# A change to a kernel

A Trainium2 kernel in Tile for eight cores. Each change is traced through the code before it is run; then its result is given, and at the end why.

## The inputs

From the reference program:

~~~python
kernel_name = 'mk_adaln_d1_jaxref_r8_02c83b'
~~~

The reference program's inputs, by name, type and shape, before any split over the cores:

~~~text
L0_attn_x: bfloat16 [2, 512, 512]
L0_attn_wq: bfloat16 [512, 4096]
L0_attn_wk: bfloat16 [512, 1024]
L0_attn_wv: bfloat16 [512, 1024]
L0_attn_wo: bfloat16 [4096, 512]
L0_ffn_w12: bfloat16 [1024, 512]
L0_ffn_b12: bfloat16 [1024]
L0_ffn_w3: bfloat16 [512, 512]
L0_ffn_b3: bfloat16 [512]
L0_c: bfloat16 [2, 512]
L0_wmod: bfloat16 [512, 3072]
~~~

## The kernel

This version passes the check below.

~~~python
from contextlib import ExitStack
import numpy as np
import ml_dtypes
import concourse.bass as bass
import concourse.tile as tile
from concourse import mybir
from concourse.libnrt import (
    CoreAddress,
    get_dma_mask_from_physical,
    logical_to_physical_core_id,
)
BF = mybir.dt.bfloat16
F32 = mybir.dt.float32
ACT = mybir.ActivationFunctionType
OP = mybir.AluOpType
AX = mybir.AxisListType
ENG = mybir.EngineType
GROUP = ("core_b", "hbm")
ORDER = """
K0@0 K1@1 rawK0 gb m2K0 Q0@2 m1K0 rawK1 m2K1 Q3@0 m1K1 rawQ0 g1Q0 m2Q0 Q1@1 rawQ3 m2Q3 da0 Q2@2 m1Q3 rawQ1 db0 m2Q1
da2 Q7@0 m1Q1 rawQ2 db2 m2Q2 Q6@1 m1Q2 rawQ7 da1 m2Q7 S020@0 db1 Q4@2 rawQ6 tt020 g1Q7 m2Q6 ex020 m1Q6 S013@1 S023@2
S033@0 tt013 rawQ4 da4 Q5@0 tt023 ex013 db4 tt033 ex023 g1Q4 S032@1 m2Q4 S030@2 rawQ5 tt032 V3@1 ex033 g1Q5 S031@0
m2Q5 S012@1 tt030 V0@2 ve3 ex032 tt031 da3 S132@2 ex030 V2@0 rp032 db3 tt132 S022@0 ex031 pn032 tt012 S133@2 tt022
S021@1 pn033 ve0 ex132 rp030 tt021 S010@0 V1@1 pn030 tt010 ex022 tt133 pn031 S110@1 S130@0 ve2 rp022 ex021 tt110
S131@2 go Xtr pn022 T030@0 tt130 ve1 ex133 pn023 S121@1 rp020 tt131 S111@0 T031@1 pn020 ex130 tt111 S011@2 M@2 pn021
rp132 te030 ex131 pn132 te031 ex111 S112@0 T020@0 pn133 rp130 tt011 ex010 T021@1 tt112 pn131 W03@0 ex110 tt121 Ma
pn130 te021 ex012 rp110 te020 S113@2 S100@0 ex011 pn110 T131@1 rp012 pn111 tt113 oe03 T130@0 rp010 te131 pn013 Mag
S120@1 ex112 pn012 S123@2 te130 W02@1 ex113 pn010 tt123 pn011 ex121 W13@0 rp112 tt100 pn112 tt120 ex123 pn113 rc121 Mb
S101@2 oe02 S122@0 Msg S103@1 pn121 T010@1 Mm oe13 T110@0 tt101 ex120 Mtr tt103 tt122 S001@2 S102@1 O3@2 ex103 rc123
rc120 te010 pn123 ex122 tt001 pn120 ex100 rc103 rc122 te110 ex101 pn122 ex001 rc100 rc101 tt102 S000@0 pn103 S002@2
T120@1 tt000 ex102 pn100 rc001 tt002 W11@1 pn101 ex000 rc102 te120 pn001 ex002 S003@1 T121@0 pn102 oe11 W01@0 tt003
rc002 te121 ex003 pn002 T100@1 rc000 W12@1 oe01 pn000 rc003 te100 pn003 W10@0 oe12 T000@0 O1@0 oe10 te000 pm3 snd3 G1
W00@1 G4 O2@0 oe00 G3 G0 G2 pm1 O0a@2 pm2 snd1 snd2 O0b@1 pm0 snd0 pm0b snd0b
"""
SWAP_BY_DMA = ('K0', 'K1', 'Q0', 'Q1', 'Q2', 'Q3', 'Q4', 'Q5', 'Q6', 'Q7')
NT = 512
HD = 128
def input_shard_spec():
    return {
        "L0_attn_x": ("core_a", None, None),
        "L0_attn_wq": (None, GROUP),
        "L0_attn_wk": (None, GROUP),
        "L0_attn_wv": (None, GROUP),
        "L0_attn_wo": (GROUP, None),
        "L0_c": ("core_a", None),
        "L0_ffn_w12": (("core_a", "core_b", "hbm"), None),
        "L0_ffn_w3": (("core_a", "core_b", "hbm"), None),
    }
def _rope_tables():
    theta, factor, hi_ff, lo_ff, orig = 500000.0, 8.0, 4.0, 1.0, 1024
    inv = 1.0 / theta ** (np.arange(0, HD, 2, dtype=np.float64) / HD)
    wavelen = 2.0 * np.pi / inv
    low_wl, high_wl = orig / lo_ff, orig / hi_ff
    smooth = (orig / wavelen - lo_ff) / (hi_ff - lo_ff)
    scaled = np.where(wavelen > low_wl, inv / factor, inv)
    mid = (wavelen <= low_wl) & (wavelen >= high_wl)
    scaled = np.where(mid, (1 - smooth) * inv / factor + smooth * inv, scaled).astype(np.float32)
    freqs = np.arange(NT, dtype=np.float32)[:, None] * scaled[None, :]
    cos, sin = np.cos(freqs).T, np.sin(freqs).T
    cos_t = np.concatenate([cos, cos], axis=0)
    sin_t = np.concatenate([sin, -sin], axis=0)
    return cos_t.astype(ml_dtypes.bfloat16), sin_t.astype(ml_dtypes.bfloat16)
def kernel(tc, ins, outs):
    nc = tc.nc
    x_d = ins["L0_attn_x"]
    wq_d, wk_d, wv_d, wo_d = (ins["L0_attn_w" + n] for n in "qkvo")
    w12_d, b12_d, w3_d, b3_d = (ins["L0_ffn_" + n] for n in ("w12", "b12", "w3", "b3"))
    c_d, wmod_d = ins["L0_c"], ins["L0_wmod"]
    out_d = outs[0]
    pid = nc.sync.partition_id()
    cos_np, sin_np = _rope_tables()
    eye = np.eye(128, dtype=ml_dtypes.bfloat16)
    tri = np.where(np.tril(np.ones((128, 128), dtype=bool)), 0.0, -1e30).astype(ml_dtypes.bfloat16)
    ca_np = np.concatenate([eye, np.roll(eye, 64, axis=1)], axis=1)
    cb_np = np.concatenate([cos_np, sin_np, tri], axis=1)
    ca_d = nc.inline_tensor(ca_np, name="consts_a")
    cb_d = nc.inline_tensor(cb_np, name="consts_b")
    with ExitStack() as st:
        cp = st.enter_context(tc.sbuf_pool(name="const", bufs=1))
        wp = st.enter_context(tc.sbuf_pool(name="work", bufs=3))
        psum = st.enter_context(tc.psum_pool(name="psum", bufs=1))
        early = ExitStack()
        ep = early.enter_context(tc.sbuf_pool(name="prologue", bufs=1))
        early.enter_context(tc.manual_schedule(engines={ENG.PE, ENG.SP, ENG.DVE, ENG.Activation, ENG.Pool}))
        def bank(kind, slot, name):
            if kind == "t":
                return psum.tile([128, 1024], BF, name=name, tag=f"t{slot}")
            return psum.tile([128, 512], F32, name=name, tag=f"{kind}{slot}")
        wz = cp.tile([128, 512], BF, name="wz")
        nc.vector.memset(wz[:], 0.0)
        def warm(n, slot):
            t = bank("s", slot, "warm")
            for _ in range(n):
                nc.tensor.matmul(t[:], lhsT=wz[:, 0:128], rhs=wz[:], start=True, stop=True)
        c_sb = cp.tile([128, 4], BF, name="c_sb")
        nc.gpsimd.dma_start(out=c_sb[:], in_=c_d[0].rearrange("(p k) -> p k", k=4))
        x_sb = ep.tile([128, 4, 512], BF, name="x_sb")
        for t, q in ((0, nc.sync), (1, nc.scalar), (2, nc.sync), (3, nc.sync)):
            q.dma_start(out=x_sb[:, t, :], in_=x_d[0][t * 128 : (t + 1) * 128, :])
        consts_a = cp.tile([128, 256], BF, name="consts_a")
        nc.scalar.dma_start(out=consts_a[:], in_=ca_d[:, :])
        ident, perm = consts_a[:, 0:128], consts_a[:, 128:256]
        wmod = ep.tile([128, 4, 1024], BF, name="wmod")
        wmod_v = wmod_d.rearrange("(p k) n -> p k n", k=4)
        for j, q in ((0, nc.sync), (1, nc.scalar)):
            q.dma_start(out=wmod[:, :, j * 512 : (j + 1) * 512], in_=wmod_v[:, :, j * 512 : (j + 1) * 512])
        w12_sb = ep.tile([128, 512], BF, name="w12_sb")
        nc.sync.dma_start(out=w12_sb[:], in_=w12_d[:, :])
        w3_sb = ep.tile([64, 512], BF, name="w3_sb")
        nc.sync.dma_start(out=w3_sb[:], in_=w3_d[:, :])
        wk = cp.tile([128, 4, 256], BF, name="wk")
        nc.sync.dma_start(out=wk[:], in_=wk_d.rearrange("(k p) n -> p k n", p=128))
        cs = cp.tile([128, 1024], BF, name="cs")
        nc.sync.dma_start(out=cs[:], in_=cb_d[:, 0:1024])
        cos_t, sin_t = cs[:, 0:512], cs[:, 512:1024]
        wq = [cp.tile([128, 4, 512], BF, name=f"wq{j}") for j in range(2)]
        wq_v = wq_d.rearrange("(k p) n -> p k n", p=128)
        nc.sync.dma_start(out=wq[0][:], in_=wq_v[:, :, 0:512])
        mask = cp.tile([128, 512], BF, name="mask")
        nc.gpsimd.memset(mask[:, 0:384], 0.0)
        nc.sync.dma_start(out=mask[:, 384:512], in_=cb_d[:, 1024:1152])
        wv = cp.tile([128, 4, 256], BF, name="wv")
        nc.sync.dma_start(out=wv[:], in_=wv_d.rearrange("(k p) n -> p k n", p=128))
        nc.sync.dma_start(out=wq[1][:], in_=wq_v[:, :, 512:1024])
        blk = pid % 4
        wmb = cp.tile([128, 4, 4, 128], BF, name="wmb")
        wo = cp.tile([128, 8, 512], BF, name="wo")
        b12 = cp.tile([128, 1024], BF, name="b12")
        nc.gpsimd.memset(b12[:], 0.0)
        b3 = cp.tile([128, 512], BF, name="b3")
        xm = cp.tile([128, 512], BF, name="xm")
        def load_gate_weights():
            nc.gpsimd.memset(wmb[0:1, 0, 0, 0:1], 0.0)
            for j, sec in enumerate((2, 5, 3, 4)):
                nc.sync.dma_start(out=wmb[:, :, j, :], in_=wmod_v[:, :, bass.ds(blk * 128 + sec * 512, 128)])
        def load_output_weights():
            nc.gpsimd.memset(wo[0:1, 0, 0:1], 0.0)
            nc.sync.dma_start(out=wo[:], in_=wo_d.rearrange("(h p) n -> p h n", p=128))
            nc.sync.dma_start(out=b12[0:1, :], in_=b12_d[:].unsqueeze(0))
            nc.sync.dma_start(out=b3[:], in_=b3_d[:].unsqueeze(0).broadcast_to([128, 512]))
            nc.sync.dma_start(out=xm[:], in_=x_d[0][bass.ds(blk * 128, 128), :])
        halves = cp.tile([128, 4], F32, name="halves")
        nc.gpsimd.memset(halves[:], -0.5)
        ones = cp.tile([128, 128], BF, name="ones")
        nc.gpsimd.memset(ones[:], 1.0)
        mean = cp.tile([128, 128], BF, name="mean")
        nc.gpsimd.memset(mean[:], 1.0 / 128)
        gath = [cp.tile([128, 2, 3, 256], BF, name=f"gath{p}") for p in range(2)]
        gath4 = cp.tile([128, 512], BF, name="gath4")
        stats = cp.tile([128, 4, 6], F32, name="stats")
        mv = cp.tile([128, 4, 2], F32, name="mv")
        rstd = cp.tile([128, 4], F32, name="rstd")
        xh = ep.tile([128, 4, 512], BF, name="xh")
        th = cp.tile([128, 4], F32, name="th")
        ch = cp.tile([128, 4], F32, name="ch")
        sc = cp.tile([128, 4], BF, name="sc")
        scb = cp.tile([128, 4, 128], BF, name="scb")
        mod1 = cp.tile([128, 8], F32, name="mod1")
        def rstd_pair(t0, between):
            for t in (t0, t0 + 1):
                nc.vector.bn_aggr(mv[:, t, :], stats[:, t, :])
            between()
            nc.vector.tensor_scalar(rstd[:, t0 : t0 + 2], mv[:, t0 : t0 + 2, 1], 1e-5, None, OP.add)
            nc.gpsimd.tensor_tensor(rstd[:, t0 : t0 + 2], rstd[:, t0 : t0 + 2], halves[:, 0:2], OP.pow)
        def normalize(t):
            nc.vector.tensor_scalar(xh[:, t, :], x_sb[:, t, :], mv[:, t, 0:1], rstd[:, t : t + 1], OP.subtract, OP.mult)
        mod_ps = {}
        def mod_cols(slot, base):
            t = mod_ps[slot] = bank("mm", slot // 4, "mod_ps")
            for j in range(4):
                for k in range(4):
                    nc.tensor.matmul(
                        t[:, j : j + 1],
                        lhsT=wmod[:, k, base + j * 128 : base + (j + 1) * 128],
                        rhs=sc[:, k : k + 1],
                        start=(k == 0),
                        stop=(k == 3),
                    )
        pts = [bank("t", j, "hT_ps") for j in range(2)]
        def transpose_x(t):
            for k in range(4):
                nc.tensor.transpose(
                    pts[k // 2][:, (k % 2) * 512 + t * 128 : (k % 2) * 512 + (t + 1) * 128], xh[:, t, k * 128 : (k + 1) * 128], ident
                )
        warm(14, 0)
        nc.vector.bn_stats(stats[:, 0, :], x_sb[:, 0, :])
        nc.vector.bn_stats(stats[:, 1, :], x_sb[:, 1, :])
        nc.vector.bn_stats(stats[:, 2, :], x_sb[:, 2, :])
        nc.scalar.activation(out=th[:], in_=c_sb[:], func=ACT.Tanh, scale=0.5)
        rstd_pair(0, lambda: nc.vector.tensor_scalar(ch[:], c_sb[:], 0.5, None, OP.mult))
        nc.vector.bn_stats(stats[:, 3, :], x_sb[:, 3, :])
        rstd_pair(2, lambda: nc.vector.scalar_tensor_tensor(sc[:], th[:], 1.0, ch[:], OP.add, OP.mult))
        nc.scalar.activation(out=scb[:], in_=sc[:].unsqueeze(2).broadcast_to([128, 4, 128]), func=ACT.Copy)
        for t in range(4):
            normalize(t)
        transpose_x(0)
        mod_cols(4, 512)
        for t in (1, 2, 3):
            transpose_x(t)
        mod_cols(0, 0)
        nc.vector.tensor_scalar(mod1[:, 4:8], mod_ps[4][:, 0:4], 1.0, None, OP.add)
        nc.vector.tensor_copy(out=mod1[:, 0:4], in_=mod_ps[0][:, 0:4])
        hT = [cp.tile([128, 512], BF, name=f"hT{k}") for k in range(4)]
        for k in range(4):
            src = pts[k // 2][:, (k % 2) * 512 : (k % 2 + 1) * 512]
            if k < 2:
                nc.vector.tensor_scalar(hT[k][:], src, mod1[:, 4 + k : 5 + k], mod1[:, k : k + 1], OP.mult, OP.add)
            else:
                nc.scalar.activation(out=hT[k][:], in_=src, func=ACT.Identity, scale=mod1[:, 4 + k : 5 + k], bias=mod1[:, k : k + 1])
        mine_w = cp.tile([128, 768], BF, name="mine_w")
        wt_bank = bank("mm", 2, "wT_ps")[:].bitcast(BF)
        wt_ps = [wt_bank[:, 0:512], wt_bank[:, 512:1024]]
        for k in range(4):
            nc.tensor.transpose(wt_ps[0][:, k * 128 : (k + 1) * 128], w12_sb[:, k * 128 : (k + 1) * 128], ident)
        for k in range(4):
            nc.tensor.transpose(wt_ps[1][:, k * 64 : (k + 1) * 64], w3_sb[:, k * 128 : (k + 1) * 128], ident[0:64, 0:64])
        nc.vector.tensor_copy(out=mine_w[:, 0:512], in_=wt_ps[0])
        nc.vector.tensor_scalar(mine_w[:, 512:768], wt_ps[1][:, 0:256], 0.5, None, OP.mult)
        early.close()
        lp = st.enter_context(tc.sbuf_pool(name="late", bufs=1))
        st.enter_context(tc.manual_schedule(engines={ENG.PE, ENG.SP, ENG.DVE, ENG.Activation, ENG.Pool}))
        pairs = (("K0", "Q0"), ("Q1", "Q2"), ("K1", "Q3"), ("Q4", "Q5"), ("Q6", "Q7"))
        qk = cp.tile([128, 10, 512], BF, name="qk")
        slot_of = {h: 2 * g + j for g, pair in enumerate(pairs) for j, h in enumerate(pair)}
        qT = [qk[:, slot_of[f"Q{h}"], :] for h in range(8)]
        kT = [qk[:, slot_of[f"K{h}"], :] for h in range(2)]
        v_sb = [cp.tile([128, 256], BF, name=f"v{t}") for t in range(4)]
        op = {}
        live = {}
        def define(name):
            def wrap(fn):
                op[name] = fn
                return fn
            return wrap
        m2_pair = {}
        def swap_add(g, a, b):
            nc.gpsimd.dma_start(out=qk[a : a + 64, 2 * g : 2 * g + 2, :], in_=m2_pair[g][b : b + 64, :, :], accum_op=OP.add)
        for g in range(5):
            op[f"da{g}"] = lambda g=g: swap_add(g, 0, 64)
            op[f"db{g}"] = lambda g=g: swap_add(g, 64, 0)
        def head(h, dst, w, col, scale):
            @define(h)
            def _(slot):
                acc = live["acc" + h] = bank("mm", slot, "qk_ps")
                for k in (0, 2, 1, 3):
                    nc.tensor.matmul(acc[:], lhsT=w[:, k, col : col + 128], rhs=hT[k][:], start=(k == 0), stop=(k == 3))
            @define("raw" + h)
            def _():
                raw = live["raw" + h] = wp.tile([128, 512], BF, name="raw", tag="raw", bufs=4)
                nc.scalar.activation(out=raw[:], in_=live["acc" + h][:], func=ACT.Copy, scale=scale)
            def times_cos(eng):
                m1 = dst
                if h not in SWAP_BY_DMA:
                    m1 = live["m1" + h] = wp.tile([128, 512], BF, name="m1", tag="m1", bufs=4)
                eng.tensor_tensor(m1[:], live["raw" + h][:], cos_t, OP.mult)
            op["m1" + h] = lambda: times_cos(nc.vector)
            op["g1" + h] = lambda: times_cos(nc.gpsimd)
            @define("m2" + h)
            def _():
                g, j = divmod(slot_of[h], 2)
                if g not in m2_pair:
                    m2_pair[g] = wp.tile([128, 2, 512], BF, name="m2", tag="m2", bufs=3)
                live["m2" + h] = m2_pair[g][:, j, :]
                nc.vector.tensor_mul(live["m2" + h], live["raw" + h][:], sin_t)
            @define("F" + h)
            def _(slot):
                r = live["r" + h] = bank("mm", slot, "rope_ps")
                nc.tensor.matmul(r[:], lhsT=ident, rhs=live["m1" + h][:], start=True, stop=False)
                nc.tensor.matmul(r[:], lhsT=perm, rhs=live["m2" + h], start=False, stop=True)
            @define("re" + h)
            def _():
                nc.scalar.activation(out=dst[:], in_=live["r" + h][:], func=ACT.Copy)
        for kv in range(2):
            head(f"K{kv}", kT[kv], wk, kv * 128, HD ** -0.5)
        for h in range(8):
            head(f"Q{h}", qT[h], wq[h // 4], (h % 4) * 128, 1.0)
        def v_block(t):
            @define(f"V{t}")
            def _(slot):
                acc = live[f"V{t}"] = bank("mm", slot, "v_ps")
                for k in range(4):
                    nc.tensor.matmul(
                        acc[:, 0:256], lhsT=hT[k][:, t * 128 : (t + 1) * 128], rhs=wv[:, k, :], start=(k == 0), stop=(k == 3)
                    )
            @define(f"ve{t}")
            def _():
                nc.scalar.activation(out=v_sb[t][:], in_=live[f"V{t}"][:, 0:256], func=ACT.Copy)
        for t in range(4):
            v_block(t)
        oT = {}
        def scores(kv, i, hh):
            n = (i + 1) * 128
            key = f"{kv}{i}{hh}"
            pair, col = f"{kv}{i}{hh // 2}", slice(hh % 2, hh % 2 + 1)
            @define("S" + key)
            def _(slot):
                s = live["s" + key] = bank("s", slot, "s_ps")
                nc.tensor.matmul(s[:, 0:n], lhsT=qT[kv * 4 + hh][:, i * 128 : n], rhs=kT[kv][:, 0:n], start=True, stop=True)
            @define("tt" + key)
            def _():
                sm = live["sm" + key] = wp.tile([128, n], F32, name="sm", tag=f"sm{i}", bufs=(8, 6, 4, 3)[i])
                nm = live["nm" + key] = wp.tile([128, 1], F32, name="nm", tag="nm", bufs=32)
                nc.vector.tensor_tensor_reduce(
                    out=sm[:],
                    in0=live["s" + key][:, 0:n],
                    in1=mask[:, 512 - n : 512],
                    scale=-1.0,
                    scalar=3e38,
                    op0=OP.add,
                    op1=OP.min,
                    accum_out=nm[:],
                )
            @define("ex" + key)
            def _():
                p = live["p" + key] = wp.tile([128, n], BF, name="p", tag=f"p{i}", bufs=8)
                if "ssum" + pair not in live:
                    live["ssum" + pair] = wp.tile([128, 2], F32, name="ssum", tag="ssum", bufs=16)
                nc.scalar.activation(
                    out=p[:], in_=live["sm" + key][:], func=ACT.Exp, bias=live["nm" + key][:], scale=-1.0, accum_out=live["ssum" + pair][:, col]
                )
            def recip(cols):
                if "rs" + pair not in live:
                    live["rs" + pair] = wp.tile([128, 2], F32, name="rs", tag="rs", bufs=16)
                nc.vector.reciprocal(live["rs" + pair][:, cols], live["ssum" + pair][:, cols])
            op["rc" + key] = lambda: recip(col)
            op["rp" + key] = lambda: recip(slice(0, 2))
            @define("pn" + key)
            def _():
                q = live["pn" + key] = wp.tile([128, n], BF, name="pn", tag=f"pn{i}", bufs=8)
                nc.gpsimd.tensor_scalar(q[:], live["p" + key][:], live["rs" + pair][:, col], 1.0, OP.mult, OP.mult)
        def turn(kv, i, g):
            key = f"{kv}{i}{g}"
            m = min(2, i + 1 - 2 * g)
            @define("T" + key)
            def _(slot):
                pt = live["pt" + key] = bank("t", slot, "pT_ps")
                for j in range(m):
                    c0 = (2 * g + j) * 128
                    for hh in range(4):
                        nc.tensor.transpose(
                            pt[:, j * 512 + hh * 128 : j * 512 + (hh + 1) * 128], live[f"pn{kv}{i}{hh}"][:, c0 : c0 + 128], ident
                        )
            def evacuate(on_act):
                pT = live["pT" + key] = wp.tile([128, m * 512], BF, name="pT", tag=f"pT{m}", bufs=4)
                if on_act:
                    nc.scalar.activation(out=pT[:], in_=live["pt" + key][:, 0 : m * 512], func=ACT.Copy)
                else:
                    nc.vector.tensor_copy(out=pT[:], in_=live["pt" + key][:, 0 : m * 512])
            op["te" + key] = lambda: evacuate(False)
            op["ta" + key] = lambda: evacuate(True)
        def weigh(kv, i):
            @define(f"W{kv}{i}")
            def _(slot):
                acc = live[f"o{kv}{i}"] = bank("mm", slot, "o_ps")
                for j in range(i + 1):
                    pT = live[f"pT{kv}{i}{j // 2}"]
                    off = (j % 2) * 512
                    nc.tensor.matmul(
                        acc[:], lhsT=v_sb[j][:, kv * 128 : (kv + 1) * 128], rhs=pT[:, off : off + 512], start=(j == 0), stop=(j == i)
                    )
            @define(f"oe{kv}{i}")
            def _():
                o = oT[kv, i] = wq[kv][:, i, :]
                nc.scalar.activation(out=o, in_=live[f"o{kv}{i}"][:], func=ACT.Copy)
        for kv in range(2):
            for i in range(4):
                for hh in range(4):
                    scores(kv, i, hh)
                for g in range((i + 2) // 2):
                    turn(kv, i, g)
                weigh(kv, i)
        recv = [cp.tile([128, 4, 256], BF, name=f"recv{h}") for h in range(2)]
        wT = cp.tile([128, 8, 768], BF, name="wT")
        gall = cp.tile([128, 8, 512], BF, name="gall")
        cc = st.enter_context(
            tc.collective(replica_groups=[list(range(8))], shared_outs=[recv[0][:], recv[1][:], *(g[:] for g in gath), gath4[:], wT[:], gall[:]], sems=9)
        )
        sem_w, sem_m, sem_r0, sem_r1, *sems_y = cc.sems
        @define("Xtr")
        def _():
            cc.remote_dma_broadcast_einops(wT[:], mine_w[:], remote_sem=sem_w, repeat="R p f -> S p R f")
            cc.wait_inc(sem_w, 16, acquire=[wT[:]])
        gm = lp.tile([128, 4, 512], BF, name="gm")
        mine_g = cp.tile([128, 512], BF, name="mine_g")
        sgn = cp.tile([128, 256], F32, name="sgn")
        mag = cp.tile([128, 256], F32, name="mag")
        @define("M")
        def _(slot):
            g_ps = live["M"] = bank("mm", slot, "g_ps")
            for k in range(4):
                nc.tensor.matmul(g_ps[:], lhsT=scb[:, k, :], rhs=wmb[:, k, :, :], start=(k == 0), stop=(k == 3))
        op["gb"] = load_gate_weights
        op["go"] = load_output_weights
        op["Msg"] = lambda: nc.vector.tensor_scalar(sgn[:], live["M"][:, 0:256], 0.0, 0.5, OP.is_ge, OP.subtract)
        op["Ma"] = lambda: nc.scalar.activation(out=mine_g[:, 256:384], in_=live["M"][:, 256:384], func=ACT.Copy)
        op["Mb"] = lambda: nc.vector.tensor_scalar(mine_g[:, 384:512], live["M"][:, 384:512], 1.0, None, OP.add)
        op["Mag"] = lambda: nc.scalar.activation(out=mag[:], in_=live["M"][:, 0:256], func=ACT.Abs, scale=2.0)
        op["Mm"] = lambda: nc.vector.scalar_tensor_tensor(mine_g[:, 0:256], mag[:], 0.5, sgn[:], OP.max, OP.mult)
        @define("Mtr")
        def _():
            cc.remote_dma_broadcast_einops(gall[:], mine_g[:], remote_sem=sem_m, repeat="R p f -> S p R f")
            cc.wait_inc(sem_m, 16, acquire=[gall[:]])
            nc.sync.dma_start(out=gm[:], in_=gall[:].rearrange("p (b r) n -> p b r n", b=2)[:, bass.ds(pid // 4, 1), :, :])
        def send(arm, to, out_ap, in_ap, sem):
            me = arm.logical % 8
            phys = logical_to_physical_core_id(arm.logical - me + to, arm.node_id_4)
            dst = CoreAddress.from_physical(phys)
            cc.remote_dma(
                out_ap,
                in_ap,
                remote_sem=sem,
                pid=dst.pnc,
                routing_id=dst.rid,
                dma_engine_mask=get_dma_mask_from_physical(arm.pa.phys, phys),
            )
        def project_out(i, name, c0, w, kind):
            part = live[f"part{i}"]
            @define("O" + name)
            def _(slot):
                acc = live["O" + name] = bank(kind, slot, "pj_ps")
                for kv in range(2):
                    for h in range(4):
                        nc.tensor.matmul(
                            acc[:, 0:w],
                            lhsT=oT[kv, i][:, h * 128 : (h + 1) * 128],
                            rhs=wo[:, kv * 4 + h, c0 : c0 + w],
                            start=(kv == 0 and h == 0),
                            stop=(kv == 1 and h == 3),
                        )
        def gate_and_send(i, name, src, c0, w):
            part = live[f"part{i}"]
            @define("pm" + name)
            def _():
                nc.vector.tensor_mul(
                    part[:, c0 : c0 + w].rearrange("p (s n) -> p s n", n=128),
                    live["O" + src][:, 0:w].rearrange("p (s n) -> p s n", n=128),
                    gm[:, c0 // 128 : (c0 + w) // 128, 0:128],
                )
            @define("snd" + name)
            def _():
                for arm in tc.SwitchCoreId([ENG.Pool], n=128):
                    me = arm.logical % 8
                    for p in range(c0 // 256, (c0 + w) // 256):
                        send(arm, (me & 4) | i, recv[p][:, me % 4, :], part[:, p * 256 : (p + 1) * 256], (sem_r0, sem_r1)[p])
        for i in range(4):
            live[f"part{i}"] = lp.tile([128, 512], BF, name=f"part{i}")
        for i in range(1, 4):
            project_out(i, str(i), 0, 512, "mm" if i > 1 else "s")
            gate_and_send(i, str(i), str(i), 0, 512)
        project_out(0, "0a", 0, 256, "s")
        project_out(0, "0b", 256, 256, "s")
        gate_and_send(0, "0", "0a", 0, 256)
        gate_and_send(0, "0b", "0b", 256, 256)
        V = nc.vector
        gb3 = lp.tile([128, 512], F32, name="gb3")
        w3g = lp.tile([128, 4, 8, 64], BF, name="w3g")
        gb = gm[:, :, 128:256]
        def fold_gate(m):
            nc.vector.tensor_tensor(
                w3g[:, m, :, :].rearrange("p (s r) n -> p s r n", s=4),
                wT[:, :, 512 + m * 64 : 512 + (m + 1) * 64].rearrange("p (s r) n -> p s r n", s=4),
                gb.rearrange("p s (r n) -> p s r n", r=2),
                OP.mult,
            )
        op["G0"] = lambda: V.tensor_tensor(gb3[:].rearrange("p (s n) -> p s n", s=4), gb, b3[:].rearrange("p (s n) -> p s n", s=4), OP.mult)
        for m in range(4):
            op[f"G{m + 1}"] = lambda m=m: fold_gate(m)
        for tok in ORDER.split():
            name, _, slots = tok.partition("@")
            op[name](*slots)
        x1 = [bank("mm", q, "rs_ps") for q in (2, 1)]
        uv = [bank("mm", 0, "f_ps")]
        filler = bank("s", 0, "filler")
        uv += [bank("s", q, "f_ps") for q in (2, 1)]
        pt = [bank("t", q, "h2_ps")[:].bitcast(F32) for q in range(2)]
        uv.append(filler)
        def bias(q):
            for m in range(2):
                r = q * 2 + m
                nc.tensor.matmul(uv[q][:, m * 128 : (m + 1) * 128], lhsT=b12[:, r * 128 : (r + 1) * 128], rhs=ones[:], start=(m == 0), stop=False)
        for p in range(2):
            nc.tensor.matmul(x1[p][:, 0:256], lhsT=ident, rhs=xm[:, p * 256 : (p + 1) * 256], start=True, stop=False)
        for p in range(2):
            cc.wait_inc((sem_r0, sem_r1)[p], 64, acquire=[recv[p][:]])
            for s in range(4):
                nc.tensor.matmul(x1[p][:, 0:256], lhsT=ident, rhs=recv[p][:, s, :], start=False, stop=(s == 3))
        for q in range(4):
            bias(q)
        for p in range(2):
            for j in range(2):
                nc.tensor.matmul(
                    pt[p][:, j * 128 : (j + 1) * 128], lhsT=gm[:, 2 * p + j, 256:384], rhs=mean[:], start=(j == 0), stop=False
                )
        for _ in range(10):
            nc.tensor.matmul(uv[3][:, 0:256], lhsT=wz[:, 0:128], rhs=wz[:, 0:256], start=False, stop=False)
        stats2 = lp.tile([128, 2, 6], F32, name="stats2")
        mv2 = cp.tile([128, 2], F32, name="mv2")
        rstd2 = cp.tile([128, 1], F32, name="rstd2")
        for p in range(2):
            nc.vector.bn_stats(stats2[:, p, :], x1[p][:, 0:256])
        nc.vector.bn_aggr(mv2[:], stats2[:])
        nc.vector.tensor_scalar(rstd2[:], mv2[:, 1:2], 1e-5, None, OP.add)
        nc.gpsimd.tensor_tensor(rstd2[:], rstd2[:], halves[:, 0:1], OP.pow)
        xc = [lp.tile([128, 256], F32, name=f"xc{p}") for p in range(2)]
        for p in range(2):
            nc.vector.scalar_tensor_tensor(
                xc[p][:].rearrange("p (s n) -> p s n", n=128),
                x1[p][:, 0:256].rearrange("p (s n) -> p s n", n=128),
                mv2[:, 0:1],
                gm[:, 2 * p : 2 * p + 2, 384:512],
                OP.subtract,
                OP.mult,
            )
        xh2 = [lp.tile([128, 256], BF, name=f"xh2_{p}") for p in range(2)]
        h2T = [lp.tile([128, 256], BF, name=f"h2T{p}") for p in range(2)]
        nc.vector.tensor_scalar(xh2[0][:], xc[0][:], rstd2[:], None, OP.mult)
        nc.vector.tensor_scalar(xh2[1][:], xc[1][:], rstd2[:], None, OP.mult)
        for p in range(2):
            for j in range(2):
                nc.tensor.matmul(
                    pt[p][:, j * 128 : (j + 1) * 128], lhsT=xh2[p][:, j * 128 : (j + 1) * 128], rhs=ident, start=False, stop=(j == 1)
                )
        nc.vector.tensor_copy(out=h2T[0][:], in_=pt[0][:, 0:256])
        nc.scalar.activation(out=h2T[1][:], in_=pt[1][:, 0:256], func=ACT.Copy)
        xb = [lp.tile([128, 256], F32, name=f"xb{p}") for p in range(2)]
        for p in range(2):
            nc.vector.tensor_add(xb[p][:], gb3[:, p * 256 : (p + 1) * 256], x1[p][:, 0:256])
        for q in range(4):
            for m in range(2):
                for k in range(4):
                    nc.tensor.matmul(
                        uv[q][:, m * 128 : (m + 1) * 128],
                        lhsT=wT[:, q * 2 + m, k * 128 : (k + 1) * 128],
                        rhs=h2T[k // 2][:, (k % 2) * 128 : (k % 2 + 1) * 128],
                        start=False,
                        stop=(m == 1 and k == 3),
                    )
        tg = [lp.tile([128, 256], F32, name=f"tg{q}") for q in range(2)]
        sg = [lp.tile([128, 256], F32, name=f"sglu{q}") for q in range(2)]
        x4 = [lp.tile([128, 256], BF, name=f"x4_{q}") for q in range(2)]
        for q in range(2):
            nc.scalar.activation(out=tg[q][:], in_=uv[q][:, 0:256], func=ACT.Tanh, scale=0.5)
            nc.vector.scalar_tensor_tensor(sg[q][:], tg[q][:], 1.0, uv[q][:, 0:256], OP.add, OP.mult)
        for q in range(2):
            nc.vector.tensor_mul(x4[q][:], sg[q][:], uv[2 + q][:, 0:256])
        y = lp.tile([128, 512], BF, name="y")
        y_ps = [bank("mm", q, "y_ps") for q in (2, 1)]
        for p in range(2):
            for m in range(4):
                nc.tensor.matmul(
                    y_ps[p][:, 0:256],
                    lhsT=x4[m // 2][:, (m % 2) * 128 : (m % 2 + 1) * 128],
                    rhs=w3g[:, m, p * 4 : (p + 1) * 4, :],
                    start=(m == 0),
                    stop=(m == 3),
                )
            nc.vector.tensor_add(y[:, p * 256 : (p + 1) * 256], y_ps[p][:, 0:256], xb[p][:])
        def half(p):
            return y[:, p * 256 : (p + 1) * 256]
        for p in range(2):
            for arm in tc.SwitchCoreId([ENG.Pool], n=128):
                me = arm.logical % 8
                if me in (1, 2, 3):
                    send(arm, 0, gath[p][:, 0, me - 1, :], half(p), sems_y[p])
                elif me > 4 and p == 1:
                    for h in range(2):
                        send(arm, 0, gath[h][:, 1, me - 5, :], half(h), sems_y[2 + h])
                elif me == 4 and p == 1:
                    send(arm, 0, gath4[:], y[:], sems_y[4])
                elif me == 0:
                    cc.wait_inc(sems_y[p], 3 * 16, acquire=[gath[p][:, 0, :, :]])
                    if p == 1:
                        for h in range(2):
                            cc.wait_inc(sems_y[2 + h], 3 * 8, acquire=[gath[h][:, 1, :, :]])
                        cc.wait_inc(sems_y[4], 8, acquire=[gath4[:]])
        out_v = out_d.rearrange("b (s p) d -> p b s d", p=128)
        def store(p, b):
            nc.sync.dma_start(out=out_v[:, b, 1:4, p * 256 : (p + 1) * 256], in_=gath[p][:, b, :, :])
        with tc.If(pid == 0):
            store(0, 0)
            store(0, 1)
            nc.sync.dma_start(out=out_v[:, 0, 0, :], in_=y[:])
            store(1, 0)
            store(1, 1)
            nc.sync.dma_start(out=out_v[:, 1, 0, :], in_=gath4[:])
~~~

## The check

Each version is built for the chip and then run in the instruction-level simulator with its race detector on. The run must end, and the outputs must be finite and agree with the reference within bounds. A version can fail by a data race, a semaphore race, a deadlock, NaN or inf, wrong values, a read of memory that it has not written, or a refusal by the build. The simulator fills memory that was never written with NaN and refuses most reads of bytes that still belong to an earlier tile. Tile gives a tile its slot at its first write; tiles of one tag take their slots in the order in which the code first writes them, while other ready work may be reordered; a deadlock over slots is found when the kernel is built.

## Change 1, to the kernel above

~~~diff
--- before.py
+++ after.py
@@ -373,9 +373,10 @@
         wT = cp.tile([128, 8, 768], BF, name="wT")
         gall = cp.tile([128, 8, 512], BF, name="gall")
         cc = st.enter_context(
-            tc.collective(replica_groups=[list(range(8))], shared_outs=[recv[0][:], recv[1][:], *(g[:] for g in gath), gath4[:], wT[:], gall[:]], sems=9)
+            tc.collective(replica_groups=[list(range(8))], shared_outs=[recv[0][:], recv[1][:], *(g[:] for g in gath), gath4[:], wT[:], gall[:]], sems=10)
         )
-        sem_w, sem_m, sem_r0, sem_r1, *sems_y = cc.sems
+        sem_w, sem_m, sem_r0, sem_r1, sem_sent, *sems_y = cc.sems
+        sent = [0] * 8
         @define("Xtr")
         def _():
             cc.remote_dma_broadcast_einops(wT[:], mine_w[:], remote_sem=sem_w, repeat="R p f -> S p R f")
@@ -405,13 +406,16 @@
             me = arm.logical % 8
             phys = logical_to_physical_core_id(arm.logical - me + to, arm.node_id_4)
             dst = CoreAddress.from_physical(phys)
+            mask = get_dma_mask_from_physical(arm.pa.phys, phys)
+            sent[me] += bin(mask).count("1")
             cc.remote_dma(
                 out_ap,
                 in_ap,
                 remote_sem=sem,
                 pid=dst.pnc,
                 routing_id=dst.rid,
-                dma_engine_mask=get_dma_mask_from_physical(arm.pa.phys, phys),
+                dma_engine_mask=mask,
+                local_sem=sem_sent,
             )
         def project_out(i, name, c0, w, kind):
             part = live[f"part{i}"]
@@ -573,6 +577,9 @@
                         for h in range(2):
                             cc.wait_inc(sems_y[2 + h], 3 * 8, acquire=[gath[h][:, 1, :, :]])
                         cc.wait_inc(sems_y[4], 8, acquire=[gath4[:]])
+                if p == 1:
+                    sources = [live[f"part{i}"][:] for i in range(4)] + [y[:]]
+                    cc.wait_inc(sem_sent, sent[me], acquire_for_writing=sources, block_collective=True)
         out_v = out_d.rearrange("b (s p) d -> p b s d", p=128)
         def store(p, b):
             nc.sync.dma_start(out=out_v[:, b, 1:4, p * 256 : (p + 1) * 256], in_=gath[p][:, b, :, :])
~~~

### Trace

1. The diff, hunk by hunk.
   - Hunk 1: `sems=9` becomes `sems=10`. The unpack gains `sem_sent` before `*sems_y`, and a Python list `sent = [0] * 8` appears.
   - Hunk 2: in `send`, the DMA mask is named `mask`, `sent[me] += bin(mask).count("1")` is added, and `cc.remote_dma` gains `local_sem=sem_sent`.
   - Hunk 3: in the last Pool switch, under `p == 1`, every arm ends with `cc.wait_inc(sem_sent, sent[me], acquire_for_writing=sources, block_collective=True)` over `part0` to `part3` and `y`.
   - No pool tag, PSUM bank, tile shape or slot changes.

2. Semaphore unpack. With ten semaphores, `sem_w, sem_m, sem_r0, sem_r1, sem_sent` take five and `sems_y` takes the other five. The uses are `sems_y[p]` (0, 1), `sems_y[2 + h]` (2, 3) and `sems_y[4]`. Index 4 exists, so this closes. One more semaphore is small against the 256 on the core, of which some are reserved, although how many Tile has already taken is not printed.

3. Names. `send` is a closure over `sent` and `sem_sent`, both assigned in `kernel` before `send` is called. `sent[me] += ...` mutates a list element and does not rebind the name, so no UnboundLocalError arises. `live[f"part{i}"]` is filled for i = 0..3 before `ORDER` runs. `y` is allocated before the last switch. These close.

4. Does one `remote_dma` raise a semaphore by the number of bits in its mask? The passing constants allow a test.
   - `sem_r0` is awaited at 64. Each core of a group of four gets one send per column half from each of the four, so 64 / 4 = 16 per send.
   - `sems_y[p]` is awaited at `3 * 16` for senders 1, 2, 3, again 16 each.
   - `sems_y[2 + h]` is awaited at `3 * 8` for senders 5, 6, 7, and `sems_y[4]` at 8 for sender 4. These are 8 each, for a route between the two groups of four.
   - So the remote increment depends on the route and is consistent with a mask of 16 or 8 engines. Whether the local semaphore takes the same count is not printed. The popcount is the natural reading and is accepted here in the change's favour.

5. Real sends of one core, by that reading. Each core executes one arm of each switch.
   - `snd1`, `snd2`, `snd3`: `range(0, 2)`, two sends each, 6 in all.
   - `snd0`: `range(0, 1)`, one. `snd0b`: `range(1, 2)`, one.
   - That is 8 sends at 16, or 128 increments of `sem_sent`.
   - y for `me` 1, 2, 3: two sends at 16, total 160. For `me` 5, 6, 7: two at 8, total 144. For `me` 4: one at 8, total 136. For `me` 0: none, total 128.

6. What does the Python counter hold at the wait? The line is `for arm in tc.SwitchCoreId([ENG.Pool], n=128):` with `me = arm.logical % 8`. The body runs at build time, once per arm, and emits that arm's instructions. The code reduces `arm.logical` modulo 8, and rebuilds a destination as `arm.logical - me + to`. Both are needed only if `arm.logical` exceeds 7, and `n=128` names 128 arms: sixteen groups of eight. The body of `SwitchCoreId` is not printed, so the arm count rests on `n=128` and on these two expressions.

7. Counter by hand, at 128 arms.
   - `snd3` is first in `ORDER`. Arm logical 0: `me = 0`, two sends, `sent[0]` = 32. Arm 1: `sent[1]` = 32. Arm 7: `sent[7]` = 32. Arm 8: `me = 0` again, `sent[0]` = 64.
   - Middle arm 64: `me = 0`, after eight earlier groups `sent[0]` goes from 256 to 288. Last arm 127: `sent[7]` = 16 × 32 = 512.
   - After all five `snd` operations, each `sent[me]` = 16 × 128 = 2048.
   - The list is keyed by `me` and never reset between arms, so it sums the sends of sixteen mutually exclusive arms.

8. The wait values. In the last switch with p = 0, `me` 1 adds 16 in each of sixteen arms: `sent[1]` = 2048 + 256 = 2304. With p = 1, arm logical 1 adds 16 and then emits a wait for 2320, whereas core 1 can ever receive 160. Arm logical 0 emits a wait for 2048, whereas core 0 receives 128. Arm 4 emits 2048 + 8 = 2056 against 136. Arm 5 emits 2048 + 16 = 2064 against 144. Later arms ask for as much or more. Whichever group of eight is simulated, no arm's target is met.

9. Could another increment make up the difference? `sem_sent` appears only as `local_sem` in `send` and in this wait. The broadcasts in `Xtr` and `Mtr` go through `remote_dma_broadcast_einops` with `sem_w` and `sem_m`, so they add nothing to `sem_sent`. If the local increment were a flat 16 per send, core 0 would still reach only 128.

10. Do the other waits suffer from the same mistake? `wait_inc(sems_y[p], 3 * 16, ...)` and `64` are constants per executed arm, not summed over arms. They stay right, so the fault lies only in the accumulated list.

11. Position of the wait. It follows the y sends in the same arm on Pool, so a correct total would be reachable. Core 0's wait comes after its receive waits, which depend on sends the other cores issued before their own wait, so no cross-core cycle arises from the placement. Only the number is unreachable.

12. Races and memory. `acquire_for_writing` over `part` and `y` is followed by no write to them. The printed reads of `y` afterwards, in `store`'s neighbour `nc.sync.dma_start(out=out_v[:, 0, 0, :], in_=y[:])`, use bytes written by `nc.vector.tensor_add(y...)`. If the sync DMA is made to wait for the Pool wait, it too stays behind. The meaning of `block_collective=True` is not shown. A single wait for a full total is also the shape the Trainium skill asks for in the DMA page, where only the full count says that all data has landed.

13. Weighing. Unpack, names, indices and placement close. The ranking fault is `sent[me]`, which sums over all traced arms with equal `arm.logical % 8`: about 2048 to 2320 is awaited where 128 to 160 arrives. Given 128 traced arms this happens on every schedule, and Pool would stop at the end of the kernel on every core. The remaining doubt is whether the unprinted `SwitchCoreId` yields fewer arms, in which case the totals of step 5 would match and the version would run through. The forecast is a hang on `sem_sent`, found either by the builder or by the simulator.

Verdict before the run: it deadlocks (chance of passing: 24 in 100).

### Result

The version deadlocked.

~~~text
concourse.bass_interp.DeadlockException: Deadlock detected!
 Core 7 deadlocked waiting for Sem105 (collective_4_88), sem=144 is_ge 2560 in instruction I-7018
 Core 7 deadlocked waiting for Sem97 (barrier_Pool_Activation_PE_DVE_SP_release), sem=0 is_ge 1 in instruction I-4962
~~~

## Trying a fix

Steps 7 and 8 found it. Core 7's `sem=144` is its true total; 2560 is the largest announced total, 2048 + 256 + 256 for `me` 1 over sixteen groups, which the join applies to every arm. The barrier line is likely a consequence. The counter needs one entry per arm.

~~~diff
--- before.py
+++ after.py
@@ -377,5 +377,5 @@
         )
         sem_w, sem_m, sem_r0, sem_r1, sem_sent, *sems_y = cc.sems
-        sent = [0] * 8
+        sent = {}
         @define("Xtr")
         def _():
@@ -408,5 +408,6 @@
             dst = CoreAddress.from_physical(phys)
             mask = get_dma_mask_from_physical(arm.pa.phys, phys)
-            sent[me] += bin(mask).count("1")
+            arm_key = (arm.logical, arm.node_id_4)
+            sent[arm_key] = sent.get(arm_key, 0) + bin(mask).count("1")
             cc.remote_dma(
                 out_ap,
@@ -580,5 +581,5 @@
                 if p == 1:
                     sources = [live[f"part{i}"][:] for i in range(4)] + [y[:]]
-                    cc.wait_inc(sem_sent, sent[me], acquire_for_writing=sources, block_collective=True)
+                    cc.wait_inc(sem_sent, sent[arm.logical, arm.node_id_4], acquire_for_writing=sources, block_collective=True)
         out_v = out_d.rearrange("b (s p) d -> p b s d", p=128)
         def store(p, b):
~~~

Each arm now sums only its own sends: 128 for `me` 0, 160 for 1 to 3, 136 for 4 and 144 for 5 to 7. The value 144 seen on core 7 supports the mask count. The join pads the smaller totals to 160. Remaining risks are an arm key that is not stable across switches and a fault in the differing totals or the blocking wait that the hang hid. These weigh less than the matched arithmetic. Chance of passing: 85 in 100.

The patched version passed the check.

The run confirms per-arm counting: the blocking wait and its differing totals passed (the patched version was not run on a chip). The patch cures the fault and gives up no part of the change. The join pads the smaller totals up to the largest, and a wait after it asks for that largest, as the 2560 on core 7 shows.

## Why change 1 failed

A core executes one arm of a switch, so the total that an arm announces may include only the sends of the arms its core executes, summed over the successive switches; what the join pads comes on top. The rule comes from the code and the runs. Before the change no send named a local semaphore, and the receive waits used constants that no traced arm adds to. A chip would hang too (not run): the Trainium skill's page "Debugging Trainium Hangs" lists unsatisfiable semaphore waits.

The trace in hindsight. The forecast was right, for the right cause: steps 6 to 8 decided it. Step 13's "about 2048 to 2320 is awaited" is false: that covers the first group only, and the totals reach 2304 + 256 = 2560. Step 4's popcount and step 6's 128 arms were readings of unprinted code; the message's two numbers bear both out. Step 8's figures are the totals that the arms announce; the wait in the message asks for the largest of all arms. Step 11 puts core 0's wait behind its receive waits; those only declare counts and hold no engine, and the step's conclusion holds. Step 12 left `block_collective=True` open; it makes the wait run on Pool. Step 10 counts the `64` among the constants of an executed arm; that wait stands outside every switch, and the step's conclusion holds. The patched version passed, so the first fault hid no second one that the check finds.

To carry over. When a wait's count is tallied in Python inside a switch over core ids, check that the tally is keyed by the arm that executes: `arm.logical % 8` over 128 traced arms sums sixteen exclusive bodies.
